# Two-phase mixture of experts: context product, then ternary quantised experts

A Trainium2 kernel in raw Bass, and a series of changes to it. Each change is traced through the code, then its result is given.

The kernel routes 2048 tokens twice: first to one of 4 context experts by token id, then to one of 8 ternary experts by router logits. In each phase `sort_vector`, `sort_pool` and `sort_tensor` build block tables for gathers and stores, and `run_ticks` then drives the scalar, vector and tensor engines, and in the first phase the pool engine too, through a software pipeline of 128-row blocks, 19 in the first phase and 23 in the second. The 24 weight matrices are loaded through two `staged` buffers, and most are turned into `ternary` while the first phase runs; the last two are handled at the start of the second phase under the semaphore `late`. PSUM is used as eight named banks, and buffers of the first phase are released as its `with ExitStack() as inner:` block ends, before those of the second are allocated. Both phases lie in one `nc.Block()`, so all order between engines comes from explicit semaphores, and `link` makes the vector engine wait for its own results.

## The inputs

The reference program's inputs, by name, type and shape:

~~~text
x: float32 [4, 512, 512]
itok_BxS_13_99985: int32 [4, 512]
ctx_2048: float32 [4, 512, 512]
L0_ffn_router_w: float32 [8, 512]
L0_ffn_wg: float32 [8, 512, 512]
L0_ffn_wu: float32 [8, 512, 512]
L0_ffn_wd: float32 [8, 512, 512]
~~~

## The kernel

This version passes the check below. Parts that the changes do not touch are left out, as marked.

~~~python
from contextlib import ExitStack
import concourse.bass as bass
from concourse import mybir
ALU = mybir.AluOpType
ACT = mybir.ActivationFunctionType
X = mybir.AxisListType.X
F32 = mybir.dt.float32
F32R = mybir.dt.float32r
BF16 = mybir.dt.bfloat16
F16 = mybir.dt.float16
I16 = mybir.dt.int16
I32 = mybir.dt.int32
U32 = mybir.dt.uint32
P = 128
N = 2048
D = 512
K = D // P
TILES = N // P
E1, E2 = 4, 8
B1 = TILES + E1 - 1
B2 = TILES + E2 - 1
MATS = 3 * E2
ID_STEP = 25000 // E1
EPS = 1e-5
QMAX = 127.0
MAGIC = 12582912.0
ROW = D + 4
SCALE_COL, OFFSET_COL, STEP_COL, CUBE_COL = range(D, D + 4)
LATE = 2
MADE = 10
DVE_COLS = 1024
RING = 4
WARM_UP1, WARM_UP2 = 20, 9
class At:
    def __init__(self, first, stride=0, turn=None):
        self.first, self.stride, self.turn = first, stride, turn
    def __add__(self, n):
        return At(self.first + n, self.stride, self.turn)
    def __sub__(self, n):
        return self + -n
    def __mul__(self, n):
        return At(self.first * n, self.stride * n, self.turn)
    def __floordiv__(self, n):
        assert self.stride % n == 0
        return At(self.first // n, self.stride // n, self.turn)
    def __mod__(self, n):
        assert self.stride % n == 0
        return self.first % n
    def __ge__(self, n):
        return self.first >= n
    @property
    def v(self):
        return self.first if self.turn is None else self.turn * self.stride + self.first
    def within(self, low, high, turns=1):
        if self.turn is not None:
            assert low <= self.first, (low, self.first)
            return True
        return low <= self.first < high
def run_ticks(eng, first, last, loop_first, unroll, turns, tick):
    for t in range(first, loop_first):
        tick(At(t))
    with eng.Fori(0, turns) as turn:
        for u in range(unroll):
            tick(At(loop_first + u, unroll, turn))
    for t in range(loop_first + unroll * turns, last + 1):
        tick(At(t))
# ... lines 67 to 70 left out
def moe_program(nc, x_in, tokens_in, ctx_in, router_in, weights_in, out):
    with ExitStack() as whole:
        stack = [whole]
        def sb(name, shape, dt):
            return stack[-1].enter_context(nc.sbuf_tensor(name, shape, dt))
        def sem(name):
            return whole.enter_context(nc.semaphore(name))
        x1_rows = nc.dram_tensor("x1_rows", [N, ROW], F32).ap()
        bank = [whole.enter_context(nc.psum_tensor(f"bank{i}", [P, D], F32)) for i in range(8)]
        ternary = sb("ternary", [P, MATS * K * D], BF16)
        ident = sb("ident", [P, P], F32)
        before = sb("before", [P, P], F32)
        ones = sb("ones", [P, P], F32)
        iota_i = sb("iota_i", [P, P], I32)
        iota = sb("iota", [P, P], F32)
        iota16 = sb("iota16", [P, P], F16)
        half_powers = sb("half_powers", [P, 2], F32)
        token1 = sb("token1", [P, TILES], F32)
        token1_i = sb("token1_i", [P, TILES], I32)
        token_ids = sb("token_ids", [P, TILES], I32)
        at_least = sb("at_least", [P, (E1 + 1) * TILES], F32)
# ... lines 92 to 125 left out
        sorted_sem = (sorted1, sorted2)
        def sort_vector(dve, link, member, n_exp, n_tiles, n_blocks, tokens, experts, gather, store, hots, lap,
                        meanwhile, before_rows):
            width = n_exp * n_tiles
            m = member[:, 0:width]
            m3 = m.rearrange("p (e t) -> p e t", e=n_exp)
            blocks, blocks_sum, excess, excess_sum, start, lift, part = (small[:, i, 0:n_exp] for i in range(7))
            count_ps = bank[7][:, 256:256 + n_exp]
            dve.tensor_reduce(part, m3, X, ALU.add)
            link(dve.tensor_tensor_scan(scan[:, 0:width], ones_wide[:, 0:width], m, 0.0, ALU.mult, ALU.add))
            link(dve.tensor_tensor(earlier[:, 0:width], scan[:, 0:width], m, ALU.subtract))
            dve.sem_inc(sorting, 1)
            meanwhile()
            dve.wait_ge(sort_pe, 2 * lap + 1)
            link(dve.tensor_scalar(blocks, count_ps, 1.0 / P, 0.5 - 0.5 / P, ALU.mult, ALU.add))
            link(dve.tensor_scalar(blocks, blocks, MAGIC, MAGIC, ALU.add, ALU.subtract))
            link(dve.scalar_tensor_tensor(excess, blocks, float(P), count_ps, ALU.mult, ALU.subtract))
            dve.tensor_tensor_scan(blocks_sum, ones[:, 0:n_exp], blocks, 0.0, ALU.mult, ALU.add)
            link(dve.tensor_tensor_scan(excess_sum, ones[:, 0:n_exp], excess, 0.0, ALU.mult, ALU.add))
            dve.tensor_tensor(start, blocks_sum, blocks, ALU.subtract)
            link(dve.tensor_tensor(lift, excess_sum, excess, ALU.subtract))
            wide = [P, n_exp, n_tiles]
            rank3 = bank[7][:, 0:width].rearrange("p (e t) -> p e t", e=n_exp)
            placed3 = placed[:, 0:width].rearrange("p (e t) -> p e t", e=n_exp)
            link(dve.tensor_tensor(placed3, rank3, small[:, 5, 0:n_exp, None].to_broadcast(wide), ALU.add))
            link(dve.tensor_tensor(placed3, placed3, m3, ALU.mult))
            link(dve.tensor_reduce(place[:, 0:n_tiles], placed[:, 0:width].rearrange("p (e t) -> p t e", e=n_exp),
                                   X, ALU.add))
            link(dve.tensor_scalar(place_block[:, 0:n_tiles], place[:, 0:n_tiles], 1.0 / P, 0.5 / P - 0.5,
                                   ALU.mult, ALU.add))
            link(dve.tensor_scalar(place_block[:, 0:n_tiles], place_block[:, 0:n_tiles], MAGIC, MAGIC,
                                   ALU.add, ALU.subtract))
            dve.scalar_tensor_tensor(place_row[:, 0:n_tiles], place_block[:, 0:n_tiles], -float(P),
                                     place[:, 0:n_tiles], ALU.mult, ALU.add).then_inc(placing, 1)
            row_hot, block_hot = hots
            wide = [P, n_tiles, n_blocks]
            link(dve.tensor_tensor(block_hot[:, :, 0:n_blocks], iota[:, None, 0:n_blocks].to_broadcast(wide),
                                   place_block[:, 0:n_tiles, None].to_broadcast(wide), ALU.is_equal))
            dve.tensor_tensor(block_hot[:, :, 0:n_blocks], block_hot[:, :, 0:n_blocks],
                              tokens[:, 0:n_tiles, None].to_broadcast(wide), ALU.mult)
            before_rows()
            dve.wait_ge(placing, lap + 1)
            for t in range(pool_tiles(n_tiles), n_tiles):
                dve.tensor_scalar(row_hot[:, t, :], iota16[:, :], place_row[:, t:t + 1], None, ALU.is_equal)\
                    .then_inc(hot_ready, 1)
            table_ps = bank[6][:, 0:n_blocks]
            dve.wait_ge(sort_pe, 2 * lap + 2)
            link(dve.tensor_scalar(pad[:, 0:n_blocks], table_ps, 0.0, None, ALU.is_equal))
            link(dve.scalar_tensor_tensor(gather[:, 0:n_blocks], table_ps, -1.0, pad[:, 0:n_blocks],
                                          ALU.add, ALU.add))
            dve.sem_inc(sorted_sem[lap], 1)
            wide = [P, n_blocks, n_exp - 1]
            started = scan[:, 0:n_blocks * (n_exp - 1)].rearrange("p (b e) -> p b e", b=n_blocks)
            link(dve.tensor_tensor(started, iota[:, 0:n_blocks, None].to_broadcast(wide),
                                   small[:, 4:5, 1:n_exp].to_broadcast(wide), ALU.is_ge))
            link(dve.tensor_reduce(expert_f[:, 0:n_blocks], started, X, ALU.add))
            link(dve.tensor_copy(experts[:, 0:n_blocks], expert_f[:, 0:n_blocks]))
            dve.sem_inc(experts_ready, 1)
            link(dve.scalar_tensor_tensor(pad[:, 0:n_blocks], pad[:, 0:n_blocks], float(2 * N), table_ps,
                                          ALU.mult, ALU.add))
            link(dve.tensor_scalar(store[:, 0:n_blocks], pad[:, 0:n_blocks], -1.0, None, ALU.add))
        def pool_tiles(n_tiles):
            return n_tiles * 2 // 7
        def sort_pool(pool, n_tiles, hots, lap):
            pool.wait_ge(placing, lap + 1)
            for t in range(pool_tiles(n_tiles)):
                pool.tensor_scalar(hots[0][:, t, :], iota16[:, :], place_row[:, t:t + 1], None, ALU.is_equal)\
                    .then_inc(pool_hot_ready, 1)
        def warm_up(pe, n):
            for _ in range(n):
                pe.matmul(bank[3][:, :], iota16[:, :], iota16[:, None, :].to_broadcast([P, K, P]), start=True, stop=True)
        def sort_tensor(pe, member, n_exp, n_tiles, n_blocks, hots, tiles_before, lap, meanwhile):
            width = n_exp * n_tiles
            pe.wait_ge(sorting, lap + 1)
            pe.matmul(bank[7][:, 0:width], before[:, :], member[:, 0:width], start=True, stop=False)
            pe.matmul(bank[7][:, 0:width], ones[:, 0:P], earlier[:, 0:width], start=False, stop=True)
            pe.matmul(bank[7][:, 256:256 + n_exp], ones[:, 0:P], small[:, 6, 0:n_exp], start=True,
                      stop=True).then_inc(sort_pe, 1)
            meanwhile()
            row_hot, block_hot = hots
            n_pool = pool_tiles(n_tiles)
            for i in range(n_tiles - n_pool):
                pe.wait_ge(hot_ready, tiles_before - pool_tiles(tiles_before) + i + 1)
                last = pe.matmul(bank[6][:, 0:n_blocks], row_hot[:, n_pool + i, :], block_hot[:, n_pool + i, 0:n_blocks],
                                 start=(i == 0), stop=(i >= n_pool and i == n_tiles - n_pool - 1))
                if i < n_pool:
                    pe.wait_ge(pool_hot_ready, pool_tiles(tiles_before) + i + 1)
                    last = pe.matmul(bank[6][:, 0:n_blocks], row_hot[:, i, :], block_hot[:, i, 0:n_blocks],
                                     start=False, stop=(i == n_tiles - n_pool - 1))
            last.then_inc(sort_pe, 1)
        ones_wide = sb("ones_wide", [P, E2 * B1], F32)
        staged = [sb(f"staged{i}", [P, K * D], F32) for i in range(2)]
        staged_in = [sem(f"staged_in{i}") for i in range(2)]
        table_read, late = sem("table_read"), sem("late")
        row_out = [sem(f"row_out{i}") for i in range(2)]
        abs_ready, mean_ready, tern, tern_act = (sem(n) for n in ("abs_ready", "mean_ready", "tern", "tern_act"))
        mean_ps = bank[6]
        def step_inverse(dve, b):
            dve.wait_ge(step_ready, (b * 2 + 2).v)
            dve.reciprocal(ln2[b % 2][:, 8:9], row[b % 2][:, STEP_COL:STEP_COL + 1]).then_inc(step_inv, 1)
        def mean_of(dve, m):
            one = bass.ds(m.v, 1)
            dve.wait_ge(mean_ready, (m + 1).v)
            dve.tensor_scalar(w_mean[:, one], mean_ps[:, bass.ds((m + 64).v, 1)], 1.0 / (D * D), EPS,
                              ALU.mult, ALU.max).then_inc(tern, 1)
        def scale_of(dve, m):
            one = bass.ds(m.v, 1)
            dve.wait_ge(tern, (m * 4 + 1).v)
            dve.reciprocal(w_scale[:, one], w_mean[:, one]).then_inc(tern, 1)
        def scale_part(dve, m):
            one = bass.ds(m.v, 1)
            dve.wait_ge(tern, (m * 4 + 2).v)
            dve.tensor_scalar(ternary[:, bass.ds((m * (K * D)).v, DVE_COLS)].bitcast(I16),
                              staged[m % 2][:, 0:DVE_COLS], w_scale[:, one], None,
                              ALU.mult).then_inc(tern, 1)
        def sum_abs(m):
            nc.scalar.wait_ge(staged_in[m % 2], ((m // 2) * 16 + 16).v)
            nc.scalar.activation(ternary[:, bass.ds((m * (K * D)).v, K * D)], staged[m % 2][:, :], ACT.Abs,
                                 accum_out=abs_sum[:, bass.ds(m.v, 1)]).then_inc(abs_ready, 1)
        def sum_mean(pe, m):
            pe.wait_ge(abs_ready, (m + 1).v)
            if m >= 1:
                pe.wait_ge(tern, (m * 4 - 3).v)
            else:
                pe.wait_ge(table_read, 1)
            pe.matmul(mean_ps[:, bass.ds((m + 64).v, 1)], ones[:, 0:P], abs_sum[:, bass.ds(m.v, 1)],
                      start=True, stop=True).then_inc(mean_ready, 1)
        def cut(dve, m, scaled):
            cols = bass.ds((m * (K * D)).v, K * D)
            dve.wait_ge(tern, scaled.v)
            dve.wait_ge(tern_act, (m + 1).v)
            dve.tensor_scalar(ternary[:, cols], ternary[:, cols].bitcast(I16), 1.0, -1.0,
                              ALU.min, ALU.max).then_inc(tern, 1)
        block = whole.enter_context(nc.Block())
        with ExitStack() as inner:
# ... lines 261 to 282 left out
            def spare(matrix, n, dt):
                first = matrix * K * D
                return ternary[:, first:first + n].bitcast(dt)
# ... lines 286 to 307 left out
            def _(sp):
# ... lines 309 to 312 left out
                def load(m):
                    if m >= 2:
                        sp.wait_ge(tern, (m * 4 - 5).v)
                        sp.wait_ge(tern_act, (m - 1).v)
                    sp.dma_start(staged[m % 2][:, :], weights_in[bass.ds(m.v, 1)].rearrange("a p n -> (a p) n"))\
                      .then_inc(staged_in[m % 2], 16)
# ... lines 319 to 326 left out
            def _(pool):
# ... lines 328 to 331 left out
                pool.memset(before[:, :], 0.0).then_inc(made, 1)
                pool.memset(ident[:, :], 0.0).then_inc(made, 1)
                pool.memset(half_powers[:, 0:1], -0.5).then_inc(made, 1)
                pool.memset(half_powers[:, 1:2], 0.5).then_inc(made, 1)
# ... lines 336 to 338 left out
                pool.affine_select(ident[:, :], ident[:, :], [[-1, P]], ALU.not_equal, 1.0, base=0,
                                   channel_multiplier=1).then_inc(made, 1)
                def gather(b):
                    if b >= RING:
                        pool.wait_ge(x1_ready, (b - (RING - 1)).v)
                        pool.sem_inc(pool_passed, 1)
                    pool.tensor_copy(gather_at[b % RING][:, :], gather1[:, bass.ds(b.v, 1)])\
                        .then_inc(gather_at_ready, 1)
                    pool.wait_ge(gather_at_ready, (b + 1).v)
                    pool.sem_inc(pool_passed, 1)
                    pool.indirect_dma_start(x[b % RING][:, :], None, x_in,
                                            bass.IndirectOffsetOnAxis(ap=gather_at[b % RING][:, :], axis=0),
                                            bounds_check=N - 1, oob_is_err=False)\
                        .then_inc(x_in_sem[b % RING], 16)
                def tick(t):
                    b = t + 1
                    if b.within(0, B1):
# ... lines 356 to 359 left out
                        pool.sem_inc(pool_passed, 1)
                        pool.tensor_scalar(s[:, 0:1], mv1[b % 2][:, 1:2], EPS, None, ALU.add).then_inc(norm1, 1)
                        pool.wait_ge(norm1, (b * 3 + 1).v)
                        pool.sem_inc(pool_passed, 1)
# ... lines 364 to 376 left out
                        pool.tensor_scalar(r[:, CUBE_COL:CUBE_COL + 1], st, st, st, ALU.mult, ALU.mult)\
                            .then_inc(quant_ready, 1)
                        pool.wait_ge(quant_ready, (b * 3 + 1).v)
                        pool.sem_inc(pool_passed, 1)
                        pool.tensor_scalar(r[:, OFFSET_COL:OFFSET_COL + 1], r[:, SCALE_COL:SCALE_COL + 1],
                                           s[:, 1:2], None, ALU.mult).then_inc(quant_ready, 1)
                    b = t + 2
                    if b.within(RING, B1):
                        gather(b)
                    if t.turn is None and t.first == -1:
                        gather(At(2))
                        gather(At(3))
                    b = t - 3
                    if b.within(0, B1 - 1):
                        pool.wait_ge(routed, (b * 2 + 2).v)
                        pool.sem_inc(pool_passed, 1)
                        pool.tensor_copy(choice[:, bass.ds(b.v, 1)], best_at[:, 0:1]).then_inc(chosen, 1)
                    b = t - 3
                    if b.within(0, B1):
                        r = row[b % 2]
                        if b >= 2:
# ... lines 398 to 408 left out
                    if b.within(0, B1):
                        s = ln2[b % 2]
                        pool.wait_ge(squares_ready, (b + 1).v)
                        pool.sem_inc(pool_passed, 1)
                        pool.tensor_scalar(s[:, 3:4], s[:, 2:3], 1.0 / D, EPS, ALU.mult, ALU.add).then_inc(norm2, 1)
                        pool.wait_ge(norm2, (b * 2 + 1).v)
                        pool.wait_ge(largest_ready, (b + 1).v)
                        pool.sem_inc(pool_passed, 1)
                        pool.tensor_tensor(s[:, 5:7], s[:, 3:5], half_powers[:, :], ALU.pow).then_inc(norm2, 1)
                        pool.wait_ge(norm2, (b * 2 + 2).v)
                        pool.sem_inc(pool_passed, 1)
                        pool.tensor_scalar(s[:, 7:8], s[:, 6:7], s[:, 5:6], None, ALU.mult).then_inc(step_ready, 1)
                        pool.wait_ge(step_ready, (b * 2 + 1).v)
                        pool.sem_inc(pool_passed, 1)
                        pool.tensor_scalar(row[b % 2][:, STEP_COL:STEP_COL + 1], s[:, 7:8], EPS, 1.0 / QMAX,
                                           ALU.max, ALU.mult).then_inc(step_ready, 1)
                sort_pool(pool, TILES, hots1, 0)
                pool.wait_ge(sorted1, 1)
                for b in range(2):
                    gather(At(b))
                run_ticks(pool, T1_FIRST, T1_LAST, T1_LOOP, T1_UNROLL, T1_TURNS, tick)
            @block.scalar
            def _(act):
                act.preload_act_table(ACT.Silu)
                for e in range(E1):
                    act.wait_ge(ctx_in_sem[e], 16)
                    nc.scalar.activation(ctx_hi[:, e * K * D:(e + 1) * K * D], ctx_raw[e], ACT.Copy)\
                        .then_inc(ctx_hi_ready, 1)
                def scale_part(m):
                    act.wait_ge(tern, (m * 4 + 2).v)
                    nc.scalar.activation(
                        ternary[:, bass.ds((m * (K * D) + DVE_COLS).v, K * D - DVE_COLS)].bitcast(I16),
                        staged[m % 2][:, DVE_COLS:], ACT.Copy, scale=w_scale[:, bass.ds(m.v, 1)])\
                        .then_inc(tern_act, 1)
                def tick(t):
                    b = t - 1
                    if b.within(0, B1):
                        act.wait_ge(pT_ready, (b + 1).v)
                        nc.scalar.activation(pT_hi[:, :], pT_ps[:, :], ACT.Copy).then_inc(pT_hi_ready, 1)
                    b = t - 2
                    if b.within(0, B1):
# ... lines 450 to 470 left out
                    if b.within(0, B1):
                        act.wait_ge(x1T_ready, (b + 1).v)
                        if b >= 1:
                            act.wait_ge(logits_ready, b.v)
                        nc.scalar.activation(x1T[:, :], x1T_ps[:, :], ACT.Copy).then_inc(x1T_copied, 1)
                    b = t + 1
                    if b.within(0, B1):
                        act.wait_ge(hT_ready, (b + 1).v)
                        if b >= 1:
                            act.wait_ge(a_ready, b.v)
                        nc.scalar.activation(hT_hi[:, :], hT_ps[:, :], ACT.Copy).then_inc(hT_hi_ready, 1)
                    m = t
                    if m.within(0, MATS - LATE):
                        scale_part(m)
                    m = t + 1
                    if m.within(0, MATS):
                        sum_abs(m)
                run_ticks(act, T1_FIRST, T1_LAST, T1_LOOP, T1_UNROLL, T1_TURNS, tick)
            @block.vector
            def _(dve):
                chain = sem("chain1")
                count = [0]
                def link(ins):
                    count[0] += 1
                    ins.then_inc(chain, 1)
                    dve.wait_ge(chain, count[0])
                dve.wait_ge(made, MADE)
                dve.wait_ge(inputs_in, 32)
                dve.tensor_copy(iota[:, :], iota_i[:, :])
                dve.tensor_copy(iota16[:, :], iota_i[:, :])
                link(dve.tensor_copy(token1[:, :], token1_i[:, :]))
                dve.memset(at_least[:, 0:TILES], 1.0)
                dve.memset(at_least[:, E1 * TILES:], 0.0)
                for e in range(1, E1):
                    last = dve.tensor_scalar(at_least[:, e * TILES:(e + 1) * TILES], token_ids[:, :],
                                             float(e * ID_STEP), None, ALU.is_ge)
                link(last)
                link(dve.tensor_tensor(member1[:, :], at_least[:, 0:E1 * TILES], at_least[:, TILES:], ALU.subtract))
                def centre_router():
                    router3 = router[:, :].rearrange("p (k e) -> p k e", k=K)
                    dve.wait_ge(router_mean_ready, 1)
                    link(dve.tensor_scalar(router_sum[:, :], logits_ps[:, 0:E2], 1.0 / D, None, ALU.mult))
                    dve.tensor_tensor(router3, router3, router_sum[:, None, :].to_broadcast([P, K, E2]),
                                      ALU.subtract).then_inc(centred, 1)
                dve.tensor_reduce(router_sum[:, :], router[:, :].rearrange("p (k e) -> p e k", k=K), X,
                                  ALU.add).then_inc(router_sum_ready, 1)
                sort_vector(dve, link, member1, E1, TILES, B1, token1, expert1, gather1, store1, hots1, 0,
                            centre_router, lambda: None)
# ... lines 519 to 521 left out
                def low_halves(e):
                    cols = slice(e * K * D, (e + 1) * K * D)
                    dve.wait_ge(ctx_hi_ready, e + 1)
                    dve.tensor_tensor(ctx_lo[:, cols], ctx_raw[e], ctx_hi[:, cols].bitcast(F32),
                                      ALU.subtract).then_inc(ctx_lo_ready, 1)
                def tick(t):
                    b = t - 2
                    if b.within(0, B1):
# ... lines 530 to 532 left out
                        dve.scalar_tensor_tensor(row[b % 2][:, 0:D], y_ps[:, :], 1.0, x[b % RING][:, :], ALU.mult,
                                                 ALU.add, accum_out=ln2[b % 2][:, 0:1]).then_inc(x1_ready, 1)
                    b = t - 3
                    if b.within(0, B1):
# ... lines 537 to 586 left out
                    if b.within(0, B1):
                        dve.wait_ge(x_in_sem[b % RING], ((b // RING) * 16 + 16).v)
                        dve.bn_stats(stats1[:, :], x[b % RING][:, :]).then_inc(moments1, 1)
                    m = t
                    if m.within(0, MATS - LATE - 1):
# ... lines 592 to 610 left out
            def _(pe):
# ... lines 612 to 616 left out
                sort_tensor(pe, member1, E1, TILES, B1, hots1, 0, 0, lambda: None)
                def transpose(ps, src):
                    for k in range(K):
                        last = pe.transpose(ps[:, k * P:(k + 1) * P], src[:, k * P:(k + 1) * P], ident[:, :])
                    return last
                def expert_of(b):
                    return pe.value_load(expert1[0:1, bass.ds(b.v, 1)], min_val=0, max_val=E1 - 1)
                def product(ps, hi, lo, e):
                    pairs = [(hi, ctx_hi), (hi, ctx_lo), (lo, ctx_hi)]
                    for n, (left, right) in enumerate(pairs):
                        for k in range(K):
                            last = pe.matmul(ps[:, :], left[:, k * P:(k + 1) * P],
                                             right[:, bass.ds(e * (K * D) + k * D, D)],
                                             start=(n == 0 and k == 0), stop=(n == 2 and k == K - 1))
                    return last
                def tick(t):
# ... lines 633 to 670 left out
                    if b.within(0, B1):
# ... lines 672 to 674 left out
                        for k in range(K):
                            last = pe.matmul(logits_ps[:, 0:E2], x1T[:, k * P:(k + 1) * P],
                                             router[:, k * E2:(k + 1) * E2], start=(k == 0), stop=(k == K - 1))
                        last.then_inc(logits_ready, 1)
                pe.wait_ge(experts_ready, 1)
                tick(At(T1_FIRST))
                warm_up(pe, WARM_UP1)
                run_ticks(pe, T1_FIRST + 1, T1_LAST, T1_LOOP, T1_UNROLL, T1_TURNS, tick)
            stack.pop()
        with ExitStack() as inner:
            stack.append(inner)
            row_hot2 = sb("row_hot2", [P, B1, P], F16)
            block_hot2 = sb("block_hot2", [P, B1, B2], F16)
            hots2 = (row_hot2, block_hot2)
            x1 = sb("x1_slots", [P, B2 * ROW], F32)
            t8 = [sb(f"t8_{i}", [P, D], F32) for i in range(2)]
            qT = [sb(f"qT{i}", [P, D], BF16) for i in range(2)]
            relu = sb("relu", [P, D], F32)
            relu2 = sb("relu2", [P, D], F32)
            prod = [sb(f"prod{i}", [P, D], F32) for i in range(2)]
            r8 = sb("r8", [P, D], F32)
            rT = [sb(f"rT{i}", [P, D], BF16) for i in range(2)]
            fac = [sb(f"fac{i}", [P, 6], F32) for i in range(2)]
            magic = sb("magic", [P, 1], F32)
            gu_mean = sb("gu_mean", [P, E2], F32)
            gu_block = sb("gu_block", [P, B2], F32)
            d_block = sb("d_block", [P, B2], F32)
            out_scale = sb("out_scale", [P, B2], F32)
            d_mean = sb("d_mean", [P, E2], F32)
            x1_in = [sem(f"x1_in{i}") for i in range(2)]
            t8_ready, tT_ready, qT_ready = (sem(n) for n in ("t8_ready", "tT_ready", "qT_ready"))
            g_ready, u_ready, relu_ready, relu2_ready = (sem(n) for n in ("g_ready", "u_ready", "relu_ready", "relu2_ready"))
            size_ready, amax_ready = sem("size_ready"), sem("amax_ready")
            prod_ready, factors, r8_ready, rT_ps_ready, rT_ready = (
                sem(n) for n in ("prod_ready", "factors", "r8_ready", "rT_ps_ready", "rT_ready"))
            d_ready, out_ready, out_done = sem("d_ready"), sem("out_ready"), sem("out_done")
            g_ps, u_ps = [bank[0], bank[1]], [bank[2], bank[3]]
            tT_ps = [bank[4], bank[7]]
            rT_ps, d_ps = bank[5], bank[6]
            def row_of(b, first, n):
                return x1[:, bass.ds((b * ROW + first).v, n)]
            @block.gpsimd
            def _(pool):
                sort_pool(pool, B1, hots2, 1)
                for i in range(2):
                    pool.wait_ge(row_out[i], 16 * ((B1 - i + 1) // 2))
                pool.wait_ge(sorted2, 1)
                for b in range(B2):
# ... lines 723 to 734 left out
            def _(act):
                def late_part(i):
                    m = MATS - LATE + i
                    act.wait_ge(late, 2 * i + 2)
                    nc.scalar.activation(ternary[:, m * K * D:(m + 1) * K * D].bitcast(I16), staged[m % 2][:, :],
                                         ACT.Copy, scale=w_scale[:, m:m + 1]).then_inc(tern_act, 1)
                late_part(0)
                sum_abs(At(MATS - 1))
                late_part(1)
                def tick(t):
# ... lines 745 to 758 left out
                        act.wait_ge(relu_ready, (b + 1).v)
                        if b >= 1:
                            act.wait_ge(prod_ready, b.v)
                        nc.scalar.activation(relu2[:, :], relu[:, :], ACT.Square).then_inc(relu2_ready, 1)
                    b = t - 2
                    if b.within(0, B2):
                        act.wait_ge(rT_ps_ready, (b + 1).v)
                        if b >= 2:
                            act.wait_ge(d_ready, (b - 1).v)
                        nc.scalar.activation(rT[b % 2][:, :], rT_ps[:, :], ACT.Copy, bias=-MAGIC)\
                            .then_inc(rT_ready, 1)
                    b = t - 1
                    if b.within(0, B2):
                        act.wait_ge(factors, (b * 4 + 4).v)
                        if b >= 1:
                            act.wait_ge(rT_ps_ready, b.v)
                        nc.scalar.activation(r8[:, :], prod[b % 2][:, :], ACT.Identity, bias=magic[:, :],
                                             scale=fac[b % 2][:, 3:4]).then_inc(r8_ready, 1)
                run_ticks(act, T2_FIRST, T2_LAST, T2_LOOP, T2_UNROLL, T2_TURNS, tick)
            @block.vector
            def _(dve):
                chain = sem("chain2")
                count = [0]
                def link(ins):
                    count[0] += 1
                    ins.then_inc(chain, 1)
                    dve.wait_ge(chain, count[0])
# ... lines 786 to 792 left out
                def last_steps():
                    step_inverse(dve, At(B1 - 1))
                    m = At(MATS - LATE - 1)
                    mean_of(dve, m)
                    scale_of(dve, m)
                    scale_part(dve, m)
                def late_scale(i):
                    one = slice(MATS - LATE + i, MATS - LATE + i + 1)
                    dve.wait_ge(mean_ready, MATS - LATE + i + 1)
                    dve.tensor_scalar(w_mean[:, one], bank[5][:, i:i + 1], 1.0 / (D * D), EPS, ALU.mult, ALU.max)\
                        .then_inc(late, 1)
                    dve.wait_ge(late, 2 * i + 1)
                    dve.reciprocal(w_scale[:, one], w_mean[:, one]).then_inc(late, 1)
                sort_vector(dve, link, member2, E2, B1, B2, table1, expert2, gather2, store2, hots2, 1,
                            last_steps, lambda: late_scale(0))
                late_scale(1)
                dve.memset(magic[:, :], MAGIC)
                link(dve.tensor_tensor(gu_mean[:, :], means[:, 0, :], means[:, 0, :], ALU.mult))
                dve.wait_ge(late, 4)
                dve.tensor_scalar(d_mean[:, :], means[:, 2, :], 1.0 / (QMAX * QMAX), None, ALU.mult)
                link(dve.scalar_tensor_tensor(gu_mean[:, :], gu_mean[:, :], QMAX, means[:, 1, :],
                                              ALU.mult, ALU.mult))
                cut(dve, At(MATS - LATE - 1), At(4 * (MATS - LATE) - 1))
                def late_cut(i):
                    m = MATS - LATE + i
                    dve.wait_ge(tern_act, m + 1)
                    cols = slice(m * K * D, (m + 1) * K * D)
                    dve.tensor_scalar(ternary[:, cols], ternary[:, cols].bitcast(I16), 1.0, -1.0,
                                      ALU.min, ALU.max).then_inc(late, 1)
                late_cut(0)
                wide = [P, B2, E2]
# ... lines 824 to 831 left out
                def tick(t):
# ... lines 833 to 838 left out
                    if b.within(0, B2):
                        dve.wait_ge(d_ready, (b + 1).v)
                        dve.wait_ge(factors, (b * 4 + 4).v)
                        dve.scalar_tensor_tensor(row_of(b, 0, D), d_ps[:, :], out_scale[:, bass.ds(b.v, 1)], row_of(b, 0, D),
                                                 ALU.mult, ALU.add).then_inc(out_ready, 1)
                    b = t - 1
                    if b.within(0, B2):
# ... lines 846 to 860 left out
                                          ALU.mult).then_inc(factors, 1)
                        dve.wait_ge(factors, (b * 4 + 2).v)
                        dve.tensor_scalar(f[:, 3:4], f[:, 1:2], f[:, 4:5], QMAX, ALU.mult, ALU.mult)\
                            .then_inc(factors, 1)
                    b = t + 1
                    if b.within(0, B2):
                        dve.wait_ge(tT_ready, (b + 1).v)
                        if b >= 2:
                            dve.wait_ge(u_ready, (b - 1).v)
                        dve.tensor_scalar(qT[b % 2][:, :], tT_ps[b % 2][:, :], MAGIC, MAGIC, ALU.add, ALU.subtract)\
                            .then_inc(qT_ready, 1)
                    b = t
                    if b.within(0, B2):
                        dve.wait_ge(u_ready, (b + 1).v)
                        dve.wait_ge(relu2_ready, (b + 1).v)
                        if b >= 2:
                            dve.wait_ge(r8_ready, (b - 1).v)
                        dve.tensor_tensor(prod[b % 2][:, :], u_ps[b % 2][:, :], relu2[:, :], ALU.mult)\
                            .then_inc(prod_ready, 1)
                run_ticks(dve, T2_FIRST, T2_LAST, T2_LOOP, T2_UNROLL, T2_TURNS, tick)
            @block.tensor
            def _(pe):
                def late_mean(i):
                    m = MATS - LATE + i
                    pe.wait_ge(abs_ready, m + 1)
                    if i >= 1:
                        pe.wait_ge(late, 2 * i)
                    pe.matmul(bank[5][:, i:i + 1], ones[:, 0:P], abs_sum[:, m:m + 1], start=True,
                              stop=True).then_inc(mean_ready, 1)
                sort_tensor(pe, member2, E2, B1, B2, hots2, TILES, 1,
                            lambda: late_mean(0))
                late_mean(1)
                def transpose(ps, src):
                    for k in range(K):
                        last = pe.transpose(ps[:, k * P:(k + 1) * P], src[:, k * P:(k + 1) * P], ident[:, :])
                    return last
                def product(ps, left, e, kind):
                    for k in range(K):
                        last = pe.matmul(ps[:, :], left[:, k * P:(k + 1) * P],
                                         ternary[:, bass.ds(e * (3 * K * D) + (kind * K + k) * D, D)],
                                         start=(k == 0), stop=(k == K - 1))
                    return last
                def expert_of(b):
                    return pe.value_load(expert2[0:1, bass.ds(b.v, 1)], min_val=0, max_val=E2 - 1)
                def tick(t):
                    e, e_down = (expert_of(b) if b.within(0, B2) else None for b in (t, t - 3))
                    b = t + 1
                    if b.within(0, B2):
                        pe.wait_ge(t8_ready, (b + 1).v)
                        if b >= 2:
                            pe.wait_ge(qT_ready, (b - 1).v)
                        transpose(tT_ps[b % 2], t8[b % 2]).then_inc(tT_ready, 1)
                    b = t
                    if b.within(0, B2):
                        pe.wait_ge(qT_ready, (b + 1).v)
                        if b >= 2:
                            pe.wait_ge(prod_ready, (b - 1).v)
                        if b.turn is None and b.first == 0:
                            pe.wait_ge(tern, 4 * (MATS - LATE))
                            pe.wait_ge(late, 3 * LATE)
                        product(g_ps[b % 2], qT[b % 2], e, 0).then_inc(g_ready, 1)
                        product(u_ps[b % 2], qT[b % 2], e, 1).then_inc(u_ready, 1)
                    b = t - 2
                    if b.within(0, B2):
                        pe.wait_ge(r8_ready, (b + 1).v)
                        if b >= 1:
                            pe.wait_ge(rT_ready, b.v)
                        transpose(rT_ps, r8).then_inc(rT_ps_ready, 1)
                    b = t - 3
                    if b.within(0, B2):
                        pe.wait_ge(rT_ready, (b + 1).v)
                        if b >= 1:
                            pe.wait_ge(out_ready, b.v)
                        product(d_ps, rT[b % 2], e_down, 2).then_inc(d_ready, 1)
                pe.wait_ge(experts_ready, 2)
                warm_up(pe, WARM_UP2)
                run_ticks(pe, T2_FIRST, T2_LAST, T2_LOOP, T2_UNROLL, T2_TURNS, tick)
            stack.pop()
def kernel(x, itok_BxS_13_99985, ctx_2048, L0_ffn_router_w, L0_ffn_wg, L0_ffn_wu, L0_ffn_wd):
    import numpy as np
    import concourse.bacc as bacc
    from concourse.bass_utils import run_bass_kernel_spmd
    def chunked(w):
        n = w.shape[0]
        w = w.transpose(0, 2, 1).reshape(n, K, P, w.shape[1])
        return np.ascontiguousarray(w.transpose(0, 2, 1, 3).reshape(n, P, -1))
    wg, wu, wd = (np.asarray(w) for w in (L0_ffn_wg, L0_ffn_wu, L0_ffn_wd))
    arrays = {
        "x_rows": np.ascontiguousarray(np.asarray(x).reshape(N, D)),
        "token_ids_in": np.ascontiguousarray(np.asarray(itok_BxS_13_99985).reshape(TILES, P).T),
        "ctx_chunks": chunked(np.asarray(ctx_2048)),
        "router_chunks": chunked(np.asarray(L0_ffn_router_w)[None])[0],
        "weight_chunks": chunked(np.stack([wg, wu, wd], axis=1).reshape(MATS, D, D)),
    }
    nc = bacc.Bacc("TRN2", target_bir_lowering=False, num_devices=1, dynamic_dma_scratch_size=4096)
    args = [nc.dram_tensor(name, a.shape, mybir.dt.from_np(a.dtype), kind="ExternalInput").ap()
            for name, a in arrays.items()]
    out = nc.dram_tensor("out_rows", (N, D), F32, kind="ExternalOutput").ap()
    moe_program(nc, *args, out)
    r = run_bass_kernel_spmd(nc, [arrays], core_ids=[0])
    return np.asarray(r.results[0]["out_rows"]).reshape(np.asarray(x).shape)
~~~

## The check

Each version is built for the chip and then run in the instruction-level simulator with its race detector on. The run must end, and the outputs must be finite and agree with the reference within bounds. A version can fail by a data race (a PSUM bank conflict among them), a semaphore race, a deadlock, NaN or inf, wrong values, a read of memory that it has not written, or a refusal by the build. The simulator fills memory that was never written with NaN and refuses most reads of bytes that still belong to an earlier tile.

## Change 1, to the kernel above

~~~diff
--- before.py
+++ after.py
@@ -30,7 +30,7 @@
 MADE = 10
 DVE_COLS = 1024
 RING = 4
-WARM_UP1, WARM_UP2 = 20, 9
+WARM_UP1, WARM_UP2 = 10, 9
 class At:
     def __init__(self, first, stride=0, turn=None):
         self.first, self.stride, self.turn = first, stride, turn
@@ -915,9 +915,6 @@
                         pe.wait_ge(qT_ready, (b + 1).v)
                         if b >= 2:
                             pe.wait_ge(prod_ready, (b - 1).v)
-                        if b.turn is None and b.first == 0:
-                            pe.wait_ge(tern, 4 * (MATS - LATE))
-                            pe.wait_ge(late, 3 * LATE)
                         product(g_ps[b % 2], qT[b % 2], e, 0).then_inc(g_ready, 1)
                         product(u_ps[b % 2], qT[b % 2], e, 1).then_inc(u_ready, 1)
                     b = t - 2
@@ -934,6 +931,8 @@
                         product(d_ps, rT[b % 2], e_down, 2).then_inc(d_ready, 1)
                 pe.wait_ge(experts_ready, 2)
                 warm_up(pe, WARM_UP2)
+                pe.wait_ge(tern, 4 * (MATS - LATE))
+                pe.wait_ge(late, 3 * LATE)
                 run_ticks(pe, T2_FIRST, T2_LAST, T2_LOOP, T2_UNROLL, T2_TURNS, tick)
             stack.pop()
 def kernel(x, itok_BxS_13_99985, ctx_2048, L0_ffn_router_w, L0_ffn_wg, L0_ffn_wu, L0_ffn_wd):
~~~

The change lowers `WARM_UP1` from 20 to 10 and moves the tensor engine's waits on `tern` and `late` from the first `product` to before the second `run_ticks`. Two things are to be checked: whether `tern` and `late` reach their counts without anything the tensor engine issues after the moved waits, and whether every `product` that reads `ternary` still comes after both waits.

`tern` rises once in each of `mean_of`, `scale_of`, `scale_part` and `cut`, so 22 matrices give 88, which is `4 * (MATS - LATE)`. The last four are the three of `last_steps`, inside `sort_vector`, and the `cut` of matrix 21, which waits for `tern` 87 and `tern_act` 22. `late` rises twice in each `late_scale(i)` and once in each `late_cut(i)`, six in all. `late_scale(1)` needs `mean_ready` 24 from `late_mean(1)`, which stands ahead of `pe.wait_ge(experts_ready, 2)`. `late_cut`, defined and first called ahead of the vector engine's `def tick(t):`, waits only for `tern_act` 23 and 24, raised by `late_part(0)` and `late_part(1)` ahead of the scalar engine's `run_ticks`. None of these increments needs a second-phase `transpose` or `product`.

The second-phase `product` calls stand in `tick`, and `tick` is entered only by the `run_ticks` below both waits. The `warm_up` matmuls above them read `iota16` alone. Every second-phase read of `ternary` by the tensor engine therefore follows `tern` 88 and `late` 6.

Verdict: it passes the check.

Result: the version passed the check.

## Change 2, to the kernel above

This one passes the check and is taken as given; a later change starts from it.

~~~diff
--- before.py
+++ after.py
@@ -79,6 +79,7 @@
         bank = [whole.enter_context(nc.psum_tensor(f"bank{i}", [P, D], F32)) for i in range(8)]
         ternary = sb("ternary", [P, MATS * K * D], BF16)
         ident = sb("ident", [P, P], F32)
+        ident16 = sb("ident16", [P, P], BF16)
         before = sb("before", [P, P], F32)
         ones = sb("ones", [P, P], F32)
         iota_i = sb("iota_i", [P, P], I32)
@@ -498,6 +499,7 @@
                 dve.wait_ge(inputs_in, 32)
                 dve.tensor_copy(iota[:, :], iota_i[:, :])
                 dve.tensor_copy(iota16[:, :], iota_i[:, :])
+                dve.tensor_copy(ident16[:, :], ident[:, :])
                 link(dve.tensor_copy(token1[:, :], token1_i[:, :]))
                 dve.memset(at_least[:, 0:TILES], 1.0)
                 dve.memset(at_least[:, E1 * TILES:], 0.0)
@@ -687,15 +689,14 @@
             block_hot2 = sb("block_hot2", [P, B1, B2], F16)
             hots2 = (row_hot2, block_hot2)
             x1 = sb("x1_slots", [P, B2 * ROW], F32)
-            t8 = [sb(f"t8_{i}", [P, D], F32) for i in range(2)]
+            t8 = [sb(f"t8_{i}", [P, D], I16) for i in range(2)]
             qT = [sb(f"qT{i}", [P, D], BF16) for i in range(2)]
             relu = sb("relu", [P, D], F32)
             relu2 = sb("relu2", [P, D], F32)
             prod = [sb(f"prod{i}", [P, D], F32) for i in range(2)]
-            r8 = sb("r8", [P, D], F32)
+            r8 = sb("r8", [P, D], I16)
             rT = [sb(f"rT{i}", [P, D], BF16) for i in range(2)]
             fac = [sb(f"fac{i}", [P, 6], F32) for i in range(2)]
-            magic = sb("magic", [P, 1], F32)
             gu_mean = sb("gu_mean", [P, E2], F32)
             gu_block = sb("gu_block", [P, B2], F32)
             d_block = sb("d_block", [P, B2], F32)
@@ -709,8 +710,8 @@
                 sem(n) for n in ("prod_ready", "factors", "r8_ready", "rT_ps_ready", "rT_ready"))
             d_ready, out_ready, out_done = sem("d_ready"), sem("out_ready"), sem("out_done")
             g_ps, u_ps = [bank[0], bank[1]], [bank[2], bank[3]]
-            tT_ps = [bank[4], bank[7]]
-            rT_ps, d_ps = bank[5], bank[6]
+            tT_ps = [bank[i][:, 0:D // 2].bitcast(BF16) for i in (4, 7)]
+            rT_ps, d_ps = bank[5][:, 0:D // 2].bitcast(BF16), bank[6]
             def row_of(b, first, n):
                 return x1[:, bass.ds((b * ROW + first).v, n)]
             @block.gpsimd
@@ -765,14 +766,14 @@
                         act.wait_ge(rT_ps_ready, (b + 1).v)
                         if b >= 2:
                             act.wait_ge(d_ready, (b - 1).v)
-                        nc.scalar.activation(rT[b % 2][:, :], rT_ps[:, :], ACT.Copy, bias=-MAGIC)\
+                        nc.scalar.activation(rT[b % 2][:, :], bank[5][:, 0:D // 2].bitcast(I16), ACT.Copy)\
                             .then_inc(rT_ready, 1)
                     b = t - 1
                     if b.within(0, B2):
                         act.wait_ge(factors, (b * 4 + 4).v)
                         if b >= 1:
                             act.wait_ge(rT_ps_ready, b.v)
-                        nc.scalar.activation(r8[:, :], prod[b % 2][:, :], ACT.Identity, bias=magic[:, :],
+                        nc.scalar.activation(r8[:, :], prod[b % 2][:, :], ACT.Copy,
                                              scale=fac[b % 2][:, 3:4]).then_inc(r8_ready, 1)
                 run_ticks(act, T2_FIRST, T2_LAST, T2_LOOP, T2_UNROLL, T2_TURNS, tick)
             @block.vector
@@ -806,7 +807,6 @@
                 sort_vector(dve, link, member2, E2, B1, B2, table1, expert2, gather2, store2, hots2, 1,
                             last_steps, lambda: late_scale(0))
                 late_scale(1)
-                dve.memset(magic[:, :], MAGIC)
                 link(dve.tensor_tensor(gu_mean[:, :], means[:, 0, :], means[:, 0, :], ALU.mult))
                 dve.wait_ge(late, 4)
                 dve.tensor_scalar(d_mean[:, :], means[:, 2, :], 1.0 / (QMAX * QMAX), None, ALU.mult)
@@ -867,8 +867,7 @@
                         dve.wait_ge(tT_ready, (b + 1).v)
                         if b >= 2:
                             dve.wait_ge(u_ready, (b - 1).v)
-                        dve.tensor_scalar(qT[b % 2][:, :], tT_ps[b % 2][:, :], MAGIC, MAGIC, ALU.add, ALU.subtract)\
-                            .then_inc(qT_ready, 1)
+                        dve.tensor_copy(qT[b % 2][:, :], tT_ps[b % 2].bitcast(I16)).then_inc(qT_ready, 1)
                     b = t
                     if b.within(0, B2):
                         dve.wait_ge(u_ready, (b + 1).v)
@@ -892,7 +891,8 @@
                 late_mean(1)
                 def transpose(ps, src):
                     for k in range(K):
-                        last = pe.transpose(ps[:, k * P:(k + 1) * P], src[:, k * P:(k + 1) * P], ident[:, :])
+                        last = pe.transpose(ps[:, k * P:(k + 1) * P], src[:, k * P:(k + 1) * P].bitcast(BF16),
+                                            ident16[:, :])
                     return last
                 def product(ps, left, e, kind):
                     for k in range(K):
~~~

## Change 3, on top of change 2

~~~diff
--- before.py
+++ after.py
@@ -202,7 +202,6 @@
             pe.matmul(bank[7][:, 0:width], ones[:, 0:P], earlier[:, 0:width], start=False, stop=True)
             pe.matmul(bank[7][:, 256:256 + n_exp], ones[:, 0:P], small[:, 6, 0:n_exp], start=True,
                       stop=True).then_inc(sort_pe, 1)
-            meanwhile()
             row_hot, block_hot = hots
             n_pool = pool_tiles(n_tiles)
             for i in range(n_tiles - n_pool):
@@ -384,9 +383,6 @@
                     b = t + 2
                     if b.within(RING, B1):
                         gather(b)
-                    if t.turn is None and t.first == -1:
-                        gather(At(2))
-                        gather(At(3))
                     b = t - 3
                     if b.within(0, B1 - 1):
                         pool.wait_ge(routed, (b * 2 + 2).v)
@@ -425,7 +421,7 @@
                                            ALU.max, ALU.mult).then_inc(step_ready, 1)
                 sort_pool(pool, TILES, hots1, 0)
                 pool.wait_ge(sorted1, 1)
-                for b in range(2):
+                for b in range(RING):
                     gather(At(b))
                 run_ticks(pool, T1_FIRST, T1_LAST, T1_LOOP, T1_UNROLL, T1_TURNS, tick)
             @block.scalar
~~~

The change deletes the `meanwhile()` call in `sort_tensor` and issues all `RING` first gathers before `run_ticks`. Two things are to be checked: whether waits that count `gather_at_ready` still mean the same progress with blocks 2 and 3 gathered earlier, and whether `mean_ready` and `late` still reach every count that `late_scale` and `late_mean` wait for.

Each `gather` adds one to `gather_at_ready` and, for blocks below `RING`, one to `pool_passed`. The four early gathers ask for `gather_at_ready` 1 to 4 in order and use slots 0 to 3 once each. After tick -1 the total of `pool_passed` is what it was. What decides lies at the other place.

In lap 0 `meanwhile` is `lambda: None`; in lap 1 it is `lambda: late_mean(0)`, the matmul that raises `mean_ready` from 22 to 23. With the call gone it is never issued. In lap 1 the vector engine reaches `before_rows()`, which is `late_scale(0)`, and waits for `mean_ready` 23. Its `row_hot` writes stand behind that wait, so `hot_ready` stays at the 12 of lap 0. The tensor engine's loop in `sort_tensor` first asks for 16 - 4 + 1, that is 13, and stops there.

`late_mean(1)` comes after that loop and also needs `late` 2, which only `late_scale(0)` can supply. The scalar engine's `late_part(0)` waits for the same `late` 2, and the pool engine for `sorted2`. Nothing can move: a deadlock.

Verdict: it deadlocks.

Result: the version deadlocked.

~~~text
DeadlockException: Deadlock detected!
simulate(): machine quiescent with 58 timeline(s) still parked — deadlock:
  core 0 I-3581: parked on SemWait { wait: SyncWait { sync_type: semaphore, id: 110, ant_name: Some("sorted2"), wait_mode: sem_ge_imm, wait_value: Some(1), wait_reg: None }, receive_overhead_ns: 8 }
  core 0 I-3766: parked on SemWait { wait: SyncWait { sync_type: semaphore, id: 116, ant_name: Some("late"), wait_mode: sem_ge_imm, wait_value: Some(2), wait_reg: None }, receive_overhead_ns: 8 }
  core 0 I-3768: parked on DeviceAcquire { device: Engine { engine: Activation, component: WAIT_STAGE }, role: OTHER, parts: DeviceParts { mask: 65535, mode: 0 } }
  core 0 I-3770: parked on DeviceAcquire { device: Engine { engine: Activation, component: WAIT_STAGE }, role: OTHER, parts: DeviceParts { mask: 65535, mode: 0 } }
[cut]
~~~

## Change 4, on top of change 1

~~~diff
--- before.py
+++ after.py
@@ -30,7 +30,7 @@
 MADE = 10
 DVE_COLS = 1024
 RING = 4
-WARM_UP1, WARM_UP2 = 10, 9
+WARM_UP1, WARM_UP2 = 20, 9
 class At:
     def __init__(self, first, stride=0, turn=None):
         self.first, self.stride, self.turn = first, stride, turn
@@ -383,9 +383,6 @@
                     b = t + 2
                     if b.within(RING, B1):
                         gather(b)
-                    if t.turn is None and t.first == -1:
-                        gather(At(2))
-                        gather(At(3))
                     b = t - 3
                     if b.within(0, B1 - 1):
                         pool.wait_ge(routed, (b * 2 + 2).v)
~~~

The change restores `WARM_UP1` to 20 and removes the calls `gather(At(2))` and `gather(At(3))` from the pool engine's tick. Two things are to be checked: whether `gather_at_ready` and each `x_in_sem` still reach the counts that their waits ask for, and whether the `warm_up` matmuls write `bank[3]` only while no other instruction uses it.

Blocks 0 and 1 are gathered ahead of `run_ticks`, and the call left in `tick` stands under `b.within(RING, B1)`, so it begins with block 4. The vector engine's `bn_stats` of block 2 waits for `x_in_sem[2]` 16. Block 2's gather is gone, and the next one for slot 2 is block 6, in pool tick 4. In tick 1 the pool engine takes `b = t + 1`, block 2, and reads `mv1[0]`, the moments that this `bn_stats` begins with its `moments1` increment. The vector engine waits for a gather by the pool engine at 0 of 16, and the pool engine stands behind those moments, three ticks short of that gather: a deadlock.

A second fault waits in tick 2: `gather(At(4))` asks for `gather_at_ready` 5 when only blocks 0, 1 and 4 have counted, which is 3. Tick 1 comes first.

`warm_up` issues 20 matmuls between `tick(At(T1_FIRST))` and `run_ticks`, where ten stood. They repeat one instruction on `bank[3]` between the same tensor instructions, in program order, so the orders around them are unchanged.

Verdict: it deadlocks.

Result: the version deadlocked.

~~~text
DeadlockException: Deadlock detected!
simulate(): machine quiescent with 7 timeline(s) still parked — deadlock:
  Core 0: PL waits for DVE, DVE waits for PL.
  The program has branches, so an instruction said to be still to come may never run.
  Core 0: PL is stuck at I-152 (EventSemaphore, just before kernel.py:361): moments1 (Sem135) is 4 and must be >= 6. DVE I-1272 (BNStats, kernel.py:586) would add 1, but DVE is stuck at it; 17 more instructions would add to it.
  Core 0: DVE is stuck at I-1272 (BNStats, kernel.py:586): x_in2 (Sem133) is 0 and must be >= 16. PL I-263 (DMACopy, kernel.py:349) would add 16, but comes 70 instructions after I-152, where PL is stuck; 1 more instruction would add to it.
[cut]
~~~
